# A change to a kernel

A Trainium2 kernel in raw Bass. Each change is traced through the code before it is run; then its result is given, and at the end why.

## The inputs

The reference program's inputs, by name, type and shape:

~~~text
L0_attn_x: float32 [4, 1024, 256]
L0_attn_norm1_w: float32 [256]
L0_attn_Wx: float32 [256, 256]
L0_attn_Wy: float32 [256, 256]
L0_attn_conv_w: float32 [4, 256]
L0_attn_conv_b: float32 [256]
L0_attn_Wi: float32 [256, 256]
L0_attn_Wa: float32 [256, 256]
L0_attn_lam: float32 [256]
L0_attn_Wo: float32 [256, 256]
L0_attn_norm2_w: float32 [256]
L0_attn_Wg: float32 [256, 1024]
L0_attn_Wu: float32 [256, 1024]
L0_attn_Wd: float32 [1024, 256]
L0_ffn_W1: float32 [256, 1024]
L0_ffn_b1: float32 [1024]
L0_ffn_W2: float32 [1024, 256]
L0_ffn_b2: float32 [256]
~~~

## The kernel

This version passes the check below. Parts that the changes do not touch are left out, as marked.

~~~python
from contextlib import ExitStack
import concourse.bass as bass
from concourse import mybir
FP32 = mybir.dt.float32
FP32R = mybir.dt.float32r
ACT = mybir.ActivationFunctionType
ALU = mybir.AluOpType
P = 128
T = 512
TT = T // P
TAPS = 4
LOOKBACK = TAPS - 1
# ... lines 13 to 19 left out
DMA = 16
def griffin_mlp_kernel(nc, x, norm1_w, Wx, Wy, conv_w, conv_b, Wi, Wa, lam, Wo, norm2_w, Wg, Wu, Wd,
                       W1, b1, W2, b2, out):
    B, S, D = x.shape
    H = Wg.shape[1]
    KD = D // P
    KH = H // P
    PAIRS = TT // 2
    CHUNKS = B * S // T
# ... lines 29 to 33 left out
    with ctx:
# ... lines 35 to 39 left out
        w_hi, w_lo = {}, {}
        for n, w in dram.items():
            w_hi[n] = sb(f"w_{n}_hi", [P, w.shape[0] // P, w.shape[1]], FP32R)
            w_lo[n] = sb(f"w_{n}_lo", [P, w.shape[0] // P, w.shape[1]], FP32R)
        WIDTH = KD * H
        raw_of = {}
        with nc.sbuf_tensor("first_tT", [P, 2, KD, T], FP32) as raw:
            first_tT = [raw[:, c, :, :] for c in range(2)]
        with nc.sbuf_tensor("raw_2", [P, WIDTH], FP32) as raw:
            raw_of["2"] = raw[:, :]
# ... lines 50 to 53 left out
        with nc.sbuf_tensor("raw_xyai", [P, 4, KD * D], FP32) as raw:
            for at, n in enumerate("xyai"):
                raw_of[n] = raw[:, at, :]
# ... lines 57 to 62 left out
        with nc.sbuf_tensor("raw_o", [P, KD * D], FP32) as raw:
            raw_of["o"] = raw[:, :]
        h1.append(sb("h1_1", [P, TT, D]))
        with nc.sbuf_tensor("raw_1", [P, WIDTH], FP32) as raw:
            raw_of["1"] = raw[:, :]
        rows = [sb(f"row{i}", [P, TT, D]) for i in range(2)]
        normed = sb("normed", [P, TT, D])
# ... lines 70 to 74 left out
        with nc.sbuf_tensor("raw_gud", [P, 3, WIDTH], FP32) as raw:
            for at, n in enumerate("gud"):
                raw_of[n] = raw[:, at, :]
# ... lines 78 to 83 left out
        VECS = {"n1": 0, "cb": 2, "lam": 4, "n2": 6, "cw": 8, "b1": 16}
# ... lines 85 to 103 left out
        GATE, UP, DOWN, SECOND, MIX = 0, 1, 2, 4, 6
        def vec(name, m):
            return vecs[:, VECS[name] + m:VECS[name] + m + 1]
        pieces = {"x": 2, "y": 2, "a": 1, "i": 1, "o": 1, "g": 2, "u": 2, "d": 2, "1": 2, "2": 2}
        def piece(ap, n, k):
            width = KD * dram[n].shape[1] * (dram[n].shape[0] // D) // pieces[n]
            return ap[:, k * width:(k + 1) * width]
        def flat(tensor):
            return tensor[:, :, :].rearrange("p k n -> p (k n)")
        def pair_of(tile, q):
            return tile[:, 2 * q:2 * q + 2, :].rearrange("p t d -> p (t d)")
        def gate_bank(r):
            return psum[SECOND] if r in (1, 3, 5) else psum[GATE]
# ... lines 117 to 132 left out
        def step_bank(i):
            return psum[(GATE, UP, MIX, MIX + 1)[i % 4]][:, 0:T // 2]
# ... lines 135 to 138 left out
        w_loaded = {n: sem(f"w_{n}_loaded") for n in dram}
        hi_split = {n: sem(f"w_{n}_hi_split") for n in dram}
        lo_split = {n: sem(f"w_{n}_lo_split") for n in dram}
# ... lines 142 to 150 left out
        x0_loaded = [sem(f"x0_loaded{q}") for q in range(PAIRS)]
# ... lines 152 to 171 left out
        tanh_a_ready = sem("tanh_a_ready")
# ... lines 173 to 189 left out
        rms2_rstd = sem("rms2_rstd")
        u_ready = sem("u_ready")
        xh_ready = sem("xh_ready")
        uT_done = sem("uT_done")
# ... lines 194 to 227 left out
        def _(sync):
            def load_x(c):
                sync.dma_start(xs[c % 2][:, :, :],
                               x_dram[c:c + 1, :, :, :].rearrange("c p t d -> (c p) t d")
                               ).then_inc(x_loaded[c % 2], DMA)
            def load_first_x(q):
                sync.dma_start(xs[0][:, 2 * q:2 * q + 2, :],
                               x_dram[0:1, :, 2 * q:2 * q + 2, :].rearrange("c p t d -> (c p) t d")
                               ).then_inc(x0_loaded[q], DMA)
            def load_w(n):
                kt = dram[n].shape[0] // P
                sync.dma_start(raw_of[n].rearrange("p (k n) -> p k n", k=kt),
                               dram[n].rearrange("(k p) n -> p k n", p=P)).then_inc(w_loaded[n], DMA)
            def store_out(c):
                for q in range(PAIRS):
                    sync.wait_ge(out_ready, 4 * c + 2 * q + 2)
                    at = c * PAIRS + q
                    sync.dma_start(out_dram[at:at + 1, :, :, :].rearrange("c p t d -> (c p) t d"),
                                   rows[c % 2][:, 2 * q:2 * q + 2, :]).then_inc(out_stored[c % 2], DMA)
            for q in range(PAIRS):
                load_first_x(q)
            for src, name, n in ((norm1_w, "n1", KD), (conv_b, "cb", KD), (lam, "lam", KD),
                                 (norm2_w, "n2", KD), (b1, "b1", KH)):
                sync.dma_start(vec_rows[VECS[name]:VECS[name] + n, :],
                               src.rearrange("(k p) -> k p", p=P)).then_inc(vecs_loaded, DMA)
            sync.dma_start(vec_rows[VECS["cw"]:VECS["cw"] + TAPS * KD, :],
                           conv_w.rearrange("t (k p) -> (t k) p", p=P)).then_inc(vecs_loaded, DMA)
# ... lines 255 to 259 left out
            sync.dma_start(b2_rows[:, :], b2.partition_broadcast(P)).then_inc(b2_loaded, DMA)
# ... lines 261 to 270 left out
            for tiles in (slice(0, 2), slice(2, 3), slice(3, 4)):
                sync.wait_ge(out_ready, TT * LAST + tiles.stop)
                at = LAST * PAIRS + tiles.start // 2
                cols = slice(tiles.start % 2, (tiles.stop - 1) % 2 + 1)
                sync.dma_start(out_dram[at:at + 1, :, cols, :].rearrange("c p t d -> (c p) t d"),
                               rows[LAST % 2][:, tiles, :]).then_inc(out_stored[LAST % 2], DMA)
            for i in range(2):
                sync.wait_ge(out_stored[i], (CHUNKS // 2 * PAIRS + i) * DMA)
        @block.tensor
        def _(pe):
            def product_step(dst, n, m, k, hi, lo):
                cols = slice(m * P, (m + 1) * P)
                nc.tensor.matmul(dst, w_hi[n][:, k, cols], hi[:, k, :], start=(k == 0), stop=False)
                nc.tensor.matmul(dst, w_hi[n][:, k, cols], lo[:, k, :], start=False, stop=False)
# ... lines 285 to 289 left out
            def product_by_tokens(dst, n, k, hi, lo, start, stop):
                nc.tensor.matmul(dst, hi, w_hi[n][:, k, :], start=start, stop=False, skip_group_check=True)
                nc.tensor.matmul(dst, hi, w_lo[n][:, k, :], start=False, stop=False, skip_group_check=True)
                return nc.tensor.matmul(dst, lo, w_hi[n][:, k, :], start=False, stop=stop, skip_group_check=True)
# ... lines 294 to 299 left out
            def transposed_by_pairs(src, c, ready, done, bank, fillers):
                for q in range(PAIRS):
                    pe.wait_ge(ready, 4 * c + 2 * q + 2)
                    for tt in (2 * q, 2 * q + 1):
                        for f in range(KD):
                            last = nc.tensor.transpose(pair_bank(bank, q)[:, f, (tt % 2) * P:(tt % 2 + 1) * P],
                                                       src[:, tt, f * P:(f + 1) * P], ident[:, :])
                    last.then_inc(done, 1)
                    keep_running(fillers[q], SECOND)
# ... lines 309 to 312 left out
            def split_done(*names):
                for n in names:
                    pe.wait_ge(hi_split[n], pieces[n])
                    pe.wait_ge(lo_split[n], pieces[n])
            def transpose_t(c):
                pe.wait_ge(uT_lo_ready, 2 * c)
                pe.wait_ge(t_ready, 4 * c + 4)
                transposed(normed, tT_done)
            def raw_weight(n):
                return raw_of[n].rearrange("p (k n) -> p k n", k=KD)
# ... lines 323 to 340 left out
            def first_out(bank):
                for q in range(PAIRS):
# ... lines 343 to 362 left out
            def mix_input(c, bank=MIX):
                for m in range(KD):
                    if bank == MIX:
                        pe.wait_ge(tanh_a_ready, 2 * c + m + 1)
# ... lines 367 to 380 left out
            def transpose_u(c):
                pe.wait_ge(u_ready, 4 * c + 4)
                transposed(normed, uT_done)
# ... lines 384 to 421 left out
            def step_up(i):
# ... lines 423 to 432 left out
                for k in range(KD):
                    nc.tensor.matmul(step_bank(i), w_hi["1"][:, k, cols], x1T_hi[:, k, half(q)], start=(k == 0),
                                     stop=False)
                    nc.tensor.matmul(step_bank(i), w_hi["1"][:, k, cols], x1T_lo[:, k, half(q)], start=False,
# ... lines 437 to 440 left out
            def step_tile(i, tt):
                m = i % KH
                at = step_cols(i).start + tt % 2 * P
                first = m == 0 and (tt % 2 == 0 or tt == TT - 1)
                return product_by_tokens(last_sum(tt), "2", m, hid_hi[:, i % SLOTS, at:at + P],
                                         hid_lo[:, i % SLOTS, at:at + P], first, m == KH - 1)
# ... lines 447 to 455 left out
            def last_second():
# ... lines 457 to 459 left out
                for q in range(PAIRS):
# ... lines 461 to 490 left out
                elif r < UNITS + 2:
                    pe.wait_ge(gelu_ready, UNITS)
                    pe.wait_ge(gu_ready, UNITS)
                    pe.wait_ge(hid_hi_ready, UNITS - LAG_UP)
                else:
                    pe.wait_ge(hid_hi_ready, w - 1)
                product(mlp_bank(w)[:, :], "1", m, x1T_hi, x1T_lo).then_inc(w1_done, 1)
            def mlp_down(w):
                c, m = divmod(w, KH)
                pe.wait_ge(hid_lo_ready, w + 1)
                if m == 0 and c >= 1:
                    pe.wait_ge(s2_ready, 2 * c)
                for tt in range(TT):
                    last = product_by_tokens(half_bank(SECOND, tt), "2", m, hid_hi[:, w % SLOTS, toks(tt)],
                                             hid_lo[:, w % SLOTS, toks(tt)], m == 0 and tt % 2 == 0, m == KH - 1)
                last.then_inc(e_done, 1)
            def units(r):
# ... lines 508 to 518 stand in the diff
                    split_done("a", "i")
                    mix_decay(1)
                    mix_input(1)
                if r == 6:
                    pe.wait_ge(t_ready, 12)
                    transposed(normed, tT_done, bank=SECOND)
                if r == KH - 1:
                    split_done("o")
                    mix_out(1)
                    down(r - 1)
                    down(r)
                    split_done("x")
                    mix_x(2, [0])
                    transposed_by_pairs(normed, 1, u_ready, uT_done, SECOND, (0, 0))
                    mix_x(2, [1])
            def round_of(r):
                p, m = divmod(r, KH)
                n = p + 1
# ... lines 537 to 567 left out
            def keep_running(times, bank):
                for _ in range(times):
                    nc.tensor.matmul(psum[bank][:, 0:P], ident[:, :], ident[:, :], start=True, stop=True)
            pe.wait_ge(ident_ready, 1)
            keep_running(8, SECOND)
            pe.wait_ge(vecs_loaded, 6 * DMA)
            nc.tensor.transpose(psum[UP][:, 0:NV], vec_rows[:, :], ident[0:NV, 0:NV]).then_inc(vecs_transposed, 1)
            keep_running(1, SECOND)
            transposed_by_pairs(normed, 0, t_ready, tT_done, MIX, (2, 3))
            pe.wait_ge(w_loaded["x"], DMA)
            first_x(0)
            keep_running(7, SECOND)
            pe.wait_ge(vecs_ready, 1)
            pe.wait_ge(w_loaded["a"], DMA)
            first_decay(GATE)
            pe.wait_ge(w_loaded["i"], DMA)
            raw_product(SECOND, "i", xb, wi_done)
            pe.wait_ge(tap_done, 2)
            pe.wait_ge(t_ready, 8)
            transposed(normed, tT_done)
# ... lines 588 to 601 stand in the diff
                round_of(r)
            down(UNITS - 1)
            last_second()
        @block.scalar
        def _(act):
            def square_first_x():
                for q in range(PAIRS):
                    act.wait_ge(x0_loaded[q], DMA)
                    for tt in (2 * q, 2 * q + 1):
                        last = nc.scalar.activation(flat(decay)[:, tt * D:(tt + 1) * D], xs[0][:, tt, :], ACT.Square,
                                                    accum_out=ss1[:, tt:tt + 1])
                    last.then_inc(x_squared, 1)
            def square_x(c):
                act.wait_ge(x_loaded[c % 2], (c // 2 + c % 2) * DMA)
                act.wait_ge(rms1_ms, x_squares(c - 1))
                if c >= 2:
                    act.wait_ge(h_ready, 2 if c == 2 else 2 * c)
                for tt in range(TT):
                    last = nc.scalar.activation(flat(decay)[:, tt * D:(tt + 1) * D], xs[c % 2][:, tt, :], ACT.Square,
                                                accum_out=ss1[:, tt:tt + 1])
                last.then_inc(x_squared, 1)
            def third_norm_t():
                act.wait_ge(uT_done, 2)
                act.wait_ge(rms1_rstd, x_squares(2))
                for tt in range(TT):
                    nc.scalar.activation(normed[:, tt, :], xs[0][:, tt, :], ACT.Copy,
# ... lines 628 to 632 left out
            def split_hi_by_pairs(dst, c, bank, done, ready):
                for q in range(PAIRS):
                    act.wait_ge(done, 2 * c + q + 1)
                    nc.scalar.activation(dst[:, :, half(q)], pair_bank(bank, q), ACT.Copy).then_inc(ready, 1)
            def conv_start(c, m):
# ... lines 638 to 642 left out
                nc.scalar.activation(xb[:, m, :], psum[MIX + m][:, :], ACT.Identity, bias=vec("cb", m),
                                     scale=vec("cw", LOOKBACK * KD + m)).then_inc(tap_done, 1)
# ... lines 645 to 648 left out
            def tanh_decay(c, bank=MIX):
                act.wait_ge(x_squared, x_squares(2 if c == 1 else max(c, 1)))
                for m in range(KD):
                    act.wait_ge(wa_done, 2 * c + m + 1)
                    nc.scalar.activation(decay[:, m, :], psum[bank + m][:, :], ACT.Tanh,
                                         scale=0.5).then_inc(tanh_a_ready, 1)
# ... lines 655 to 661 left out
            def exp_decay(c):
                for m in range(KD):
                    act.wait_ge(tanh_a_ready, 2 * c + m + 1)
                    nc.scalar.activation(decay[:, m, :], decay[:, m, :], ACT.Exp, bias=half_c[:, m:m + 1],
# ... lines 666 to 680 left out
            def gelu_y(c, bank=MIX):
                if c == 1:
                    act.wait_ge(wo_done, PAIRS)
# ... lines 684 to 689 left out
            def square_h1(c):
                act.wait_ge(rms2_ms, h1_squares(c - 1))
                for tt in range(TT):
                    act.wait_ge(h1_ready, 2 * c + tt // 2 + 1)
                    last = nc.scalar.activation(flat(inp)[:, tt * D:(tt + 1) * D], h1[c % 2][:, tt, :], ACT.Square,
                                                accum_out=ss2[:, tt:tt + 1])
                last.then_inc(h1_squared, 1)
            def square_first_h1(c):
                if c:
                    act.wait_ge(rms2_ms, h1_squares(c - 1))
                for q in range(PAIRS):
                    act.wait_ge(h1_ready, 2 * c + q + 1)
                    for tt in (2 * q, 2 * q + 1):
                        last = nc.scalar.activation(flat(inp)[:, tt * D:(tt + 1) * D], h1[c][:, tt, :], ACT.Square,
                                                    accum_out=ss2[:, tt:tt + 1])
                    last.then_inc(h1_squared, 1)
            def first_norm_u(c):
                act.wait_ge(tT_done, 4 + 2 * c)
                for q in range(PAIRS):
                    act.wait_ge(rms2_rstd, 2 * c + q + 1)
                    for tt in (2 * q, 2 * q + 1):
                        nc.scalar.activation(normed[:, tt, :], h1[c][:, tt, :], ACT.Copy,
                                             scale=rstd2[:, tt:tt + 1]).then_inc(u_ready, 1)
# ... lines 713 to 718 left out
            def relu(w):
# ... lines 720 to 724 left out
                nc.scalar.activation(hid_raw[:, w % SLOTS, :], bank[:, :], ACT.Relu,
                                     bias=vec("b1", m)).then_inc(relu_ready, 1)
                if w >= SLOTS:
                    act.wait_ge(e_done, w - SLOTS + 1)
                nc.scalar.activation(hid_hi[:, w % SLOTS, :], bank[:, :], ACT.Relu,
                                     bias=vec("b1", m)).then_inc(hid_hi_ready, 1)
            def step_relu(i):
# ... lines 732 to 736 left out
                nc.scalar.activation(hid_raw[:, i % SLOTS, step_cols(i)], step_bank(i), ACT.Relu,
                                     bias=vec("b1", i % KH)).then_inc(step_relu_ready, 1)
# ... lines 739 to 742 left out
                nc.scalar.activation(hid_hi[:, i % SLOTS, step_cols(i)], step_bank(i), ACT.Relu,
                                     bias=vec("b1", i % KH)).then_inc(step_hi_ready, 1)
            def weight_hi(n, norm=None, ks=None):
                act.wait_ge(w_loaded[n], DMA)
                for k in range(pieces[n]) if ks is None else ks:
                    dst, src = piece(flat(w_hi[n]), n, k), piece(raw_of[n], n, k)
                    if norm:
                        ins = nc.scalar.activation(dst, src, ACT.Copy, scale=vec(norm, k))
                    else:
                        ins = nc.scalar.activation(dst, src, ACT.Copy)
                    ins.then_inc(hi_split[n], 1)
            def units(r):
                return 0 <= r < UNITS
            def first_period(r):
                n = 1
                gelu_gate(r)
                if r == 0:
                    weight_hi("a")
                    weight_hi("i")
                    weight_hi("1", ks=[0])
                if r == 1:
                    weight_hi("1", ks=[1])
                    weight_hi("o")
                    xb_hi(n, [0])
                    weight_hi("2", ks=[0])
                    xb_hi(n, [1])
# ... lines 769 to 777 stand in the diff
                    square_decay(n)
                    act.preload_act_table(ACT.Gelu_apprx_tanh)
                if r == 4:
                    gate_scale(n)
                    act.preload_act_table(ACT.Gelu_apprx_tanh)
                if r == 5:
                    third_norm_t()
                if r == 6:
                    hy_hi(n)
                if r == 7:
                    act.wait_ge(lo_split["2"], pieces["2"])
                    split_hi(tT_hi, tT_done, tT_hi_ready, 2, bank=SECOND)
                    square_first_h1(n)
                    first_norm_u(n)
                    split_hi_by_pairs(uT_hi, n, SECOND, uT_done, uT_hi_ready)
            def round_of(r):
                p, m = divmod(r, KH)
# ... lines 795 to 818 left out
                if mixing:
                    if m == 7:
                        split_hi(uT_hi, uT_done, uT_hi_ready, n)
                if units(r - LAG_UP):
                    relu(r - LAG_UP)
                if mixing:
                    if m == 0:
                        conv_start(n, 0)
                    if m == 4:
                        gate_scale(n)
                        act.preload_act_table(ACT.Gelu_apprx_tanh)
                    if m == 6 and n + 1 < CHUNKS:
                        square_x(n + 1)
            square_first_x()
            act.wait_ge(vecs_transposed, 1)
            nc.scalar.activation(vecs[:, :], psum[UP][:, 0:NV], ACT.Copy).then_inc(vecs_ready, 1)
            act.wait_ge(vecs_ready, 1)
            nc.scalar.activation(sp[:, 0, :], vecs[:, VECS["lam"]:VECS["lam"] + KD], ACT.Abs).then_inc(lam_abs, 1)
            act.wait_ge(lam_abs, 1)
            nc.scalar.activation(sp[:, 1, :], sp[:, 0, :], ACT.Exp, scale=-1.0).then_inc(lam_exp, 1)
            act.wait_ge(tT_done, 1)
            for f in range(KD):
                nc.scalar.activation(first_tT[0][:, f, half(0)], pair_bank(MIX, 0)[:, f, :], ACT.Copy,
                                     scale=vec("n1", f)).then_inc(first_tT_ready, 1)
# ... lines 843 to 849 stand in the diff
            tanh_input(0, bank=SECOND)
# ... lines 851 to 865 stand in the diff
            for r in range(KH, UNITS):
                round_of(r)
            for w in (UNITS - KH - 2, UNITS - KH - 1):
                relu(w)
            for q in range(PAIRS):
                act.wait_ge(x1T_done, 2 * LAST + q + 1)
                nc.scalar.activation(x1T_hi[:, :, half(q)], pair_bank(MIX, q), ACT.Copy).then_inc(x1T_hi_ready, 1)
            for i in range(STEPS):
                step_relu(i)
        @block.vector
        def _(dve):
            def split_lo(dst, hi, hi_ready, ready, c, bank=MIX):
                for f in range(KD):
                    dve.wait_ge(hi_ready, 2 * c + f + 1)
                    nc.vector.tensor_tensor(dst[:, f, :], psum[bank + f][:, :], hi[:, f, :].bitcast(FP32),
                                            ALU.subtract).then_inc(ready, 1)
            def split_lo_by_pairs(dst, hi, c, bank, hi_ready, ready):
                for q in range(PAIRS):
# ... lines 884 to 886 left out
            def first_norm_t():
                for q in range(PAIRS):
                    dve.wait_ge(rms1_rstd, q + 1)
                    for tt in (2 * q, 2 * q + 1):
                        nc.vector.tensor_scalar(normed[:, tt, :], xs[0][:, tt, :], rstd1[:, tt:tt + 1], None,
                                                ALU.mult).then_inc(t_ready, 1)
            def squared_decay():
                dve.wait_ge(xtail_saved, 1)
                for m in range(KD):
                    dve.wait_ge(a_ready, m + 1)
                    nc.vector.tensor_tensor(xv[:, m, 0:T], decay[:, m, :], decay[:, m, :],
                                            ALU.mult).then_inc(a_squared, 1)
                    room(0, [m])
            def convolve_half(c, step, m):
                tap = LOOKBACK - 1 - step
                if step == 0:
                    dve.wait_ge(xhead_ready, c + 1)
                    dve.wait_ge(xraw_ready, 2 * c + m + 1)
                    dve.wait_ge(tap_done, 2 * c + m + 1)
                else:
                    dve.wait_ge(taps_added, taps_done(c, step - 1, m))
                nc.vector.scalar_tensor_tensor(
                    xb[:, m, :], xv[:, m, tap:tap + T], vec("cw", tap * KD + m), xb[:, m, :],
                    ALU.mult, ALU.add).then_inc(taps_added, 1)
            def convolve(c, step):
                for m in range(KD):
                    convolve_half(c, step, m)
# ... lines 914 to 923 left out
            def gated_input(c, ms=range(KD)):
                for m in ms:
                    dve.wait_ge(tanh_i_ready, 2 * c + m + 1)
                    nc.vector.scalar_tensor_tensor(inp[:, m, :], inp[:, m, :], 1.0, xb[:, m, :], ALU.add,
                                                   ALU.mult).then_inc(ix_ready, 1)
            def scan_input(c, m):
                dve.wait_ge(gate_ready, 2 * c + m + 1)
                dve.wait_ge(ix_ready, 2 * c + m + 1)
                nc.vector.tensor_tensor(inp[:, m, :], inp[:, m, :], xv[:, m, 0:T], ALU.mult).then_inc(b_ready, 1)
            def scan(c, m):
# ... lines 934 to 937 left out
                nc.vector.tensor_tensor_scan(xv[:, m, 0:T], decay[:, m, :], inp[:, m, :],
                                             0.0 if begins else h_last[:, m:m + 1],
                                             ALU.mult, ALU.add).then_inc(h_ready, 1)
            def gated(c, ms=range(KD)):
                for m in ms:
# ... lines 943 to 945 left out
                    nc.vector.tensor_tensor(gy[:, m, :], gy[:, m, :], xv[:, m, 0:T],
                                            ALU.mult).then_inc(hy_ready, 1)
# ... lines 948 to 952 left out
            def add_mix(c, q, bank=MIX):
                dve.wait_ge(wo_done, 2 * c + q + 1)
                nc.vector.tensor_tensor(pair_of(h1[c % 2], q), psum[bank + q][:, :], pair_of(xs[c % 2], q),
                                        ALU.add).then_inc(h1_ready, 1)
# ... lines 957 to 967 left out
            def normalise(c, i, q, ready):
                row = rows[c % 2]
                dve.wait_ge(ln_rstd_ready[i], 2 * c + q + 1)
                for tt in (2 * q, 2 * q + 1):
                    nc.vector.tensor_scalar(row[:, tt, :], row[:, tt, :], ln_mv[i][:, tt, 0:1],
                                            ln_rstd[i][:, tt:tt + 1], ALU.subtract, ALU.mult).then_inc(ready, 1)
            def first_sum(c):
                dve.wait_ge(d_done, 8 * c + 8)
                dve.wait_ge(xh_ready, 2 * c + 2)
                if c >= 2:
                    dve.wait_ge(out_stored[c % 2], c // 2 * PAIRS * DMA)
                for q in range(PAIRS):
                    nc.vector.tensor_tensor(pair_of(rows[c % 2], q), psum[DOWN + q][:, :], pair_of(h1[c % 2], q),
                                            ALU.add).then_inc(s1_ready, 1)
            def second_sum(c):
                dve.wait_ge(e_done, 8 * c + 8)
                dve.wait_ge(b2_added, 4 * c + 4)
                for q in range(PAIRS):
                    total = pair_of(rows[c % 2], q)
                    nc.vector.tensor_tensor(total, psum[SECOND + q][:, :], total,
                                            ALU.add).then_inc(s2_ready, 1)
            def gate_times_up(r):
                dve.wait_ge(gelu_ready, r + 1)
                dve.wait_ge(up_done, r + 1)
                nc.vector.tensor_tensor(gu_raw[:, r % SLOTS, :], up_bank(r)[:, :], gu_raw[:, r % SLOTS, :],
                                        ALU.mult).then_inc(gu_ready, 1)
# ... lines 994 to 1006 left out
            def last_tile_sum(tt):
                total = rows[LAST % 2][:, tt, :]
                dve.wait_ge(tile_e_done, tt - 1)
                nc.vector.tensor_tensor(total, last_sum(tt), total, ALU.add).then_inc(s2_ready, 1)
# ... lines 1011 to 1014 left out
            def last_tile_norm(tt):
                total = rows[LAST % 2][:, tt, :]
                dve.wait_ge(ln_rstd_ready[1], 2 * LAST + tt)
                nc.vector.tensor_scalar(total, total, ln_mv[1][:, tt, 0:1], ln_rstd[1][:, tt:tt + 1],
                                        ALU.subtract, ALU.mult).then_inc(out_ready, 1)
            def weight_lo(n, norm=None, ks=None):
                for k in range(pieces[n]) if ks is None else ks:
                    dve.wait_ge(hi_split[n], k + 1)
                    dst, src = piece(flat(w_lo[n]), n, k), piece(raw_of[n], n, k)
                    hi = piece(flat(w_hi[n]), n, k).bitcast(FP32)
                    if norm:
                        ins = nc.vector.scalar_tensor_tensor(dst, src, vec(norm, k), hi, ALU.mult, ALU.subtract)
                    else:
                        ins = nc.vector.tensor_tensor(dst, src, hi, ALU.subtract)
                    ins.then_inc(lo_split[n], 1)
# ... lines 1030 to 1036 left out
            def first_period(r):
# ... lines 1038 to 1042 left out
                if r == 0:
                    convolve_half(n, 1, 0)
                if r == 1:
                    convolve_half(n, 2, 0)
                if r == 2:
                    weight_lo("a")
                if r == 3:
                    weight_lo("y", "n1")
# ... lines 1051 to 1057 left out
                if r == 0:
                    convolve_half(n, 1, 1)
                if r == 1:
                    convolve_half(n, 2, 1)
                    xb_lo(n)
                if r == 2:
                    weight_lo("i")
                    weight_lo("x", "n1")
                if r == 3:
                    weight_lo("1")
                    weight_lo("2")
                    weight_lo("d", ks=[1])
                    weight_lo("o")
                if r == 4:
                    for k in range(KD):
                        scan_input(n, k)
                    scan(n, 0)
                if r == 5:
                    scan(n, 1)
                    gated(n, [1])
                if r == 7:
                    add_mix(n, 1)
                    split_lo(tT_lo, tT_hi, tT_hi_ready, tT_lo_ready, 0, bank=SECOND)
                    first_sum(0)
                    statistics(0, 0, 0, s1_ready)
                    split_lo_by_pairs(uT_lo, uT_hi, 1, SECOND, uT_hi_ready, uT_lo_ready)
                    statistics(0, 0, 1, s1_ready)
            def round_of(r):
# ... lines 1086 to 1098 stand in the diff
                    normalise(s, 1, 0, out_ready)
                    normalise(s, 1, 1, out_ready)
                if m == 5 and mixing:
                    scan_both(n)
                if m == 6 and mixing:
                    for q in range(PAIRS):
                        add_mix(n, q)
                if units(r):
                    gate_times_up(r)
# ... lines 1108 to 1114 stand in the diff
                    if m == 4:
                        gated_input(n)
                    if m == 5:
                        gated(n)
                        hy_lo(n)
                    if m == 7:
                        split_lo(uT_lo, uT_hi, uT_hi_ready, uT_lo_ready, n)
                if m == 3 and second:
                    statistics(s, 1, 0, s2_ready)
# ... lines 1124 to 1133 stand in the diff
                    first_sum(f)
                    statistics(f, 0, 0, s1_ready)
                    statistics(f, 0, 1, s1_ready)
                if m == 3 and second:
                    statistics(s, 1, 1, s2_ready)
                if units(r - LAG_UP):
                    hidden_lo(r - LAG_UP)
            steps = 0
            def lam_stepped(ins):
                nonlocal steps
                steps += 1
                ins.then_inc(lam_step, 1)
                dve.wait_ge(lam_step, steps)
            first_norm_t()
            dve.wait_ge(vecs_ready, 1)
            dve.wait_ge(tT_done, 2)
            for f in range(KD):
                nc.vector.tensor_scalar(first_tT[0][:, f, half(1)], pair_bank(MIX, 1)[:, f, :], vec("n1", f), None,
                                        ALU.mult).then_inc(first_tT_ready, 1)
            lams = vecs[:, VECS["lam"]:VECS["lam"] + KD]
            e, z, s, poly = (sp[:, i, :] for i in (1, 2, 3, 4))
            dve.wait_ge(lam_exp, 1)
            lam_stepped(nc.vector.tensor_scalar(z, e, 2.0, None, ALU.add))
            lam_stepped(nc.vector.reciprocal(s, z))
            lam_stepped(nc.vector.tensor_tensor(s, s, e, ALU.mult))
            lam_stepped(nc.vector.tensor_tensor(z, s, s, ALU.mult))
            lam_stepped(nc.vector.tensor_scalar(poly, z, 1.0 / 17.0, None, ALU.mult))
            for odd in range(15, 5, -2):
                lam_stepped(nc.vector.scalar_tensor_tensor(poly, poly, 1.0 / odd, z, ALU.add, ALU.mult))
            for m in range(KD):
                for step in range(LOOKBACK):
                    convolve_half(0, step, m)
            for odd in range(5, 1, -2):
                lam_stepped(nc.vector.scalar_tensor_tensor(poly, poly, 1.0 / odd, z, ALU.add, ALU.mult))
            lam_stepped(nc.vector.scalar_tensor_tensor(poly, poly, 1.0, s, ALU.add, ALU.mult))
# ... lines 1169 to 1174 stand in the diff
            for f in range(KD):
                nc.vector.tensor_scalar(first_tT[1][:, f, :], psum[MIX + f][:, :], vec("n1", f), None,
                                        ALU.mult).then_inc(first_tT_ready, 1)
# ... lines 1178 to 1188 stand in the diff
            weight_lo("d", ks=[0])
            for r in range(KH):
                first_period(r)
            for r in range(KH, UNITS):
                round_of(r)
            dve.wait_ge(d_done, UNITS)
            dve.wait_ge(xh_ready, 2 * CHUNKS)
            dve.wait_ge(out_stored[LAST % 2], LAST // 2 * PAIRS * DMA)
            for q in range(PAIRS):
                nc.vector.tensor_tensor(pair_of(rows[LAST % 2], q), psum[DOWN + q][:, :], pair_of(h1[LAST % 2], q),
                                        ALU.add).then_inc(s1_ready, 1)
                statistics(LAST, 0, q, s1_ready)
            hidden_lo(UNITS - KH - 2)
            normalise(LAST, 0, 0, x1_ready)
            normalise(LAST, 0, 1, x1_ready)
            hidden_lo(UNITS - KH - 1)
            for q in range(PAIRS):
# ... lines 1206 to 1208 left out
            for i in range(STEPS):
# ... lines 1210 to 1216 left out
                if i == 10:
# ... lines 1218 to 1220 left out
                    nc.vector.tensor_tensor(total, psum[DOWN][:, :], total, ALU.add).then_inc(s2_ready, 1)
# ... lines 1222 to 1230 left out
        def _(pool):
            def first_rms(c, ss, squared, ms_done, rstd, rstd_ready):
                for q in range(PAIRS):
                    tiles = slice(2 * q, 2 * q + 2)
                    pool.wait_ge(squared, 2 * c + q + 1)
                    nc.gpsimd.tensor_scalar(rstd[:, tiles], ss[:, tiles], 1.0 / D, RMS_EPS, ALU.mult,
                                            ALU.add).then_inc(ms_done, 1)
# ... lines 1238 to 1240 left out
            def rms(count, ss, squared, ms_done, rstd, rstd_ready):
                pool.wait_ge(squared, count)
                nc.gpsimd.tensor_scalar(rstd[:, :], ss[:, :], 1.0 / D, RMS_EPS, ALU.mult,
                                        ALU.add).then_inc(ms_done, 1)
                pool.wait_ge(ms_done, count)
                nc.gpsimd.tensor_tensor(rstd[:, :], rstd[:, :], minus_half[:, :], ALU.pow).then_inc(rstd_ready, 1)
            def norm_t(c):
                if c == 1:
                    pool.wait_ge(tT_done, 2)
                elif c >= 2:
                    pool.wait_ge(uT_done, 2 * c)
                pool.wait_ge(rms1_rstd, x_squares(c))
                for tt in range(TT):
                    nc.gpsimd.tensor_scalar(normed[:, tt, :], xs[c % 2][:, tt, :], rstd1[:, tt:tt + 1], 0.0,
                                            ALU.mult, ALU.add).then_inc(t_ready, 1)
# ... lines 1256 to 1267 left out
            def norm_u(c):
                rms(h1_squares(c), ss2, h1_squared, rms2_ms, rstd2, rms2_rstd)
                pool.wait_ge(tT_done, 2 * c + 2)
                pool.wait_ge(rms2_rstd, h1_squares(c))
                for tt in range(TT):
                    nc.gpsimd.tensor_scalar(normed[:, tt, :], h1[c % 2][:, tt, :], rstd2[:, tt:tt + 1], 0.0,
                                            ALU.mult, ALU.add).then_inc(u_ready, 1)
            def add_x_h1(c):
                pool.wait_ge(u_ready, 4 * c + 4)
                for q in range(PAIRS):
                    total = pair_of(h1[c % 2], q)
                    nc.gpsimd.tensor_tensor(total, total, pair_of(xs[c % 2], q), ALU.add).then_inc(xh_ready, 1)
            def ln_scale(c, i, q):
                pool.wait_ge(mv_done[i], 2 * c + q + 1)
                pair_rstd = ln_rstd[i][:, 2 * q:2 * q + 2]
                nc.gpsimd.tensor_scalar(pair_rstd, ln_mv[i][:, 2 * q:2 * q + 2, 1], 1.0, LN_EPS, ALU.mult,
                                        ALU.add).then_inc(ve_done[i], 1)
                pool.wait_ge(ve_done[i], 2 * c + q + 1)
                nc.gpsimd.tensor_tensor(pair_rstd, pair_rstd, minus_half[:, 0:2],
                                        ALU.pow).then_inc(ln_rstd_ready[i], 1)
            def add_b2(c):
                row = rows[c % 2]
                pool.wait_ge(x1T_done, 2 * c + 2)
                for tt in range(TT):
                    nc.gpsimd.tensor_tensor(row[:, tt, :], row[:, tt, :], b2_rows[:, :],
                                            ALU.add).then_inc(b2_added, 1)
            def gate_hi(r):
                pool.wait_ge(gu_ready, r + 1)
                if r >= SLOTS:
# ... lines 1297 to 1308 stand in the diff
                mixing, first, second = n < CHUNKS, 0 <= f < CHUNKS, 0 <= s < CHUNKS
                if p == 0:
                    gate_hi(r)
                    if r == 3:
                        rms(x_squares(2), ss1, x_squared, rms1_ms, rstd1, rms1_rstd)
                    if r == 7:
# ... lines 1315 to 1320 stand in the diff
                    if m == 1:
# ... lines 1322 to 1328 stand in the diff
                    for q in range(PAIRS):
                        ln_scale(s, 1, q)
                if m == 3 and first:
                    add_b2(f)
                if mixing:
                    if m == 6:
                        norm_u(n)
                        if n + 1 < CHUNKS:
                            rms(x_squares(n + 1), ss1, x_squared, rms1_ms, rstd1, rms1_rstd)
                    if m == 7:
                        if n + 1 < CHUNKS:
                            norm_t(n + 1)
                        add_x_h1(n)
            nc.gpsimd.memset(ident[:, :], 0.0).then_inc(ident_zero, 1)
            nc.gpsimd.memset(minus_half[:, :], -0.5)
            pool.wait_ge(ident_zero, 1)
            nc.gpsimd.affine_select(out=ident[:, :], in_=ident[:, :], compare_op=ALU.not_equal, fill=1.0,
                                    base=0, pattern=[[-1, P]], channel_multiplier=1).then_inc(ident_ready, 1)
            head(0)
            first_rms(0, ss1, x_squared, rms1_ms, rstd1, rms1_rstd)
            pool.wait_ge(t_ready, 4)
            rms(x_squares(1), ss1, x_squared, rms1_ms, rstd1, rms1_rstd)
            norm_t(1)
# ... lines 1352 to 1362 stand in the diff
                ln_scale(LAST, 0, q)
            add_b2(LAST)
            for q in range(PAIRS):
                ln_scale(LAST - 1, 1, q)
            ln_scale(LAST, 1, 0)
            for tt in (2, 3):
                pool.wait_ge(mv_done[1], 2 * LAST + tt)
                tile_rstd = ln_rstd[1][:, tt:tt + 1]
                nc.gpsimd.tensor_scalar(tile_rstd, ln_mv[1][:, tt:tt + 1, 1], 1.0, LN_EPS, ALU.mult,
                                        ALU.add).then_inc(ve_done[1], 1)
                pool.wait_ge(ve_done[1], 2 * LAST + tt)
                nc.gpsimd.tensor_tensor(tile_rstd, tile_rstd, minus_half[:, 0:1],
                                        ALU.pow).then_inc(ln_rstd_ready[1], 1)
_INS = ["L0_attn_x", "L0_attn_norm1_w", "L0_attn_Wx", "L0_attn_Wy", "L0_attn_conv_w", "L0_attn_conv_b",
        "L0_attn_Wi", "L0_attn_Wa", "L0_attn_lam", "L0_attn_Wo", "L0_attn_norm2_w", "L0_attn_Wg",
        "L0_attn_Wu", "L0_attn_Wd", "L0_ffn_W1", "L0_ffn_b1", "L0_ffn_W2", "L0_ffn_b2"]
_OUTS = [((4, 1024, 256), "float32")]
# ... lines 1380 to 1397 left out
~~~

## The check

Each version is built for the chip and then run in the instruction-level simulator with its race detector on. The run must end, and the outputs must be finite and agree with the reference within bounds. A version can fail by a data race, a semaphore race, a deadlock, NaN or inf, wrong values, a read of memory that it has not written, or a refusal by the build. The simulator fills memory that was never written with NaN and refuses most reads of bytes that still belong to an earlier tile.

## Change 1, to the kernel above

~~~diff
--- before.py
+++ after.py
@@ -508,11 +508,9 @@
                 return 0 <= r < UNITS
             def first_period(r):
                 gate_up(r)
-                if r == 1:
-                    pe.wait_ge(hi_split["d"], pieces["d"])
-                    pe.wait_ge(lo_split["d"], 1)
-                if r == 5:
-                    pe.wait_ge(lo_split["d"], pieces["d"])
+                if r in (1, 5):
+                    pe.wait_ge(hi_split["d"], 1 + r // 5)
+                    pe.wait_ge(lo_split["d"], 1 + r // 5)
                 if 1 <= r < KH - 1:
                     down(r - 1)
                 if r == 3:
@@ -588,14 +586,12 @@
             pe.wait_ge(w_loaded["y"], DMA)
             raw_product(DOWN, "y", first_tT[0], wy_done)
             first_x(1)
-            pe.wait_ge(tanh_a_ready, KD)
-            keep_running(4, GATE)
             pe.wait_ge(w_loaded["o"], DMA)
             pe.wait_ge(tanh_i_ready, KD)
             first_out(SECOND)
             pe.wait_ge(gy_ready, KD)
             raw_product(DOWN, "y", first_tT[1], wy_done)
-            transposed_by_pairs(normed, 0, u_ready, uT_done, GATE, (3, 5))
+            transposed_by_pairs(normed, 0, u_ready, uT_done, GATE, (0, 5))
             for r in range(KH):
                 first_period(r)
             for r in range(KH, UNITS):
@@ -769,9 +765,11 @@
                 if r == 2:
                     weight_hi("x", "n1")
                     weight_hi("y", "n1")
+                    weight_hi("d", ks=[1])
                 if r == 3:
                     weight_hi("2", ks=[1])
                     square_x(2)
+                    act.preload_act_table(ACT.Exp)
                     tanh_decay(n)
                     exp_decay(n)
                     tanh_input(n)
@@ -843,7 +841,7 @@
             conv_start(0, 0)
             conv_start(0, 1)
             square_x(1)
-            weight_hi("g", "n2", ks=[0])
+            weight_hi("g", "n2")
             tanh_decay(0, bank=GATE)
             act.wait_ge(consts_ready, 1)
             exp_decay(0)
@@ -851,15 +849,14 @@
             gate_scale(0)
             act.preload_act_table(ACT.Gelu_apprx_tanh)
             gelu_y(0, bank=DOWN)
-            weight_hi("g", "n2", ks=[1])
-            weight_hi("u", "n2", ks=[0])
+            weight_hi("u", "n2")
             conv_start(1, 0)
             conv_start(1, 1)
             square_first_h1(0)
-            weight_hi("u", "n2", ks=[1])
             first_norm_u(0)
             split_hi_by_pairs(uT_hi, 0, GATE, uT_done, uT_hi_ready)
             gelu_y(1, bank=DOWN)
+            weight_hi("d", ks=[0])
             act.wait_ge(lo_split["g"], pieces["g"])
             for r in range(KH):
                 first_period(r)
@@ -1086,13 +1083,11 @@
                 p, m = divmod(r, KH)
                 n, f, s = p + 1, p - 1, p - 2
                 mixing, first, second = n < CHUNKS, 0 <= f < CHUNKS, 0 <= s < CHUNKS
-                if m == 1 and first:
+                if r == KH or m == 1 and f >= 1 and first:
                     normalise(f, 0, 0, x1_ready)
                     normalise(f, 0, 1, x1_ready)
                 if m == 2 and first:
                     split_lo(x1T_lo, x1T_hi, x1T_hi_ready, x1T_lo_ready, f)
-                if m == 2 and p == 1:
-                    convolve(n, 2)
                 if m == 3 and second:
                     second_sum(s)
                 if m == 4 and second:
@@ -1108,7 +1103,11 @@
                 if mixing:
                     if m == 0 and p >= 2:
                         split_lo(tT_lo, tT_hi, tT_hi_ready, tT_lo_ready, n - 2)
-                    if m == 1:
+                    if r == KH:
+                        convolve_half(n, 0, 0)
+                    if r == KH + 1:
+                        convolve_half(n, 1, 0)
+                    if m == 1 and p >= 2:
                         convolve(n, 0)
                     if m == 2:
                         xb_lo(n)
@@ -1124,10 +1123,14 @@
                 if units(r):
                     gate_lo(r)
                 if mixing:
-                    if m == 1:
+                    if r == KH:
+                        convolve_half(n, 0, 1)
+                    if r == KH + 1:
+                        convolve_half(n, 1, 1)
+                        convolve(n, 2)
+                    if m == 1 and p >= 2:
                         convolve(n, 1)
-                        if p > 1:
-                            convolve(n, 2)
+                        convolve(n, 2)
                     if m == 4:
                         room(n)
                 if m == 0 and f >= 1 and first:
@@ -1169,6 +1172,7 @@
             lam_stepped(nc.vector.tensor_scalar(z, lams, 0.0, -0.5 * C_CONST, ALU.max, ALU.mult))
             nc.vector.scalar_tensor_tensor(half_c[:, :], poly, -C_CONST, z, ALU.mult,
                                            ALU.add).then_inc(consts_ready, 1)
+            weight_lo("g", "n2", ks=[0])
             squared_decay()
             gated_input(0, [0])
             dve.wait_ge(tT_done, 4)
@@ -1178,11 +1182,13 @@
             gated_input(0, [1])
             scan_both(0)
             gated(0)
+            weight_lo("g", "n2", ks=[1])
             add_mix(0, 0, bank=SECOND)
             convolve_half(1, 0, 0)
             add_mix(0, 1, bank=SECOND)
+            dve.wait_ge(rms2_rstd, 1)
             convolve_half(1, 0, 1)
-            weight_lo("g", "n2")
+            dve.wait_ge(rms2_rstd, 2)
             weight_lo("u", "n2", ks=[0])
             split_lo_by_pairs(uT_lo, uT_hi, 0, GATE, uT_hi_ready, uT_lo_ready)
             weight_lo("u", "n2", ks=[1])
@@ -1297,12 +1303,6 @@
                     pool.wait_ge(d_done, r - SLOTS + 1)
                 nc.gpsimd.tensor_scalar(gu_hi[:, r % SLOTS, :], gu_raw[:, r % SLOTS, :], 1.0, 0.0, ALU.mult,
                                         ALU.add).then_inc(gu_hi_ready, 1)
-            def weight_hi(n, norm=None, ks=None):
-                pool.wait_ge(w_loaded[n], DMA)
-                for k in range(pieces[n]) if ks is None else ks:
-                    nc.gpsimd.tensor_scalar(piece(flat(w_hi[n]), n, k), piece(raw_of[n], n, k),
-                                            vec(norm, k) if norm else 1.0, 0.0,
-                                            ALU.mult, ALU.add).then_inc(hi_split[n], 1)
             def round_of(r):
                 p, m = divmod(r, KH)
                 n, f, s = p + 1, p - 1, p - 2
@@ -1315,6 +1315,9 @@
                         first_rms(n, ss2, h1_squared, rms2_ms, rstd2, rms2_rstd)
                         add_x_h1(n)
                     return
+                if r == KH:
+                    for q in range(PAIRS):
+                        ln_scale(0, 0, q)
                 if mixing:
                     if m == 0:
                         head(n)
@@ -1322,7 +1325,7 @@
                         tail(n)
                 if r < UNITS:
                     gate_hi(r)
-                if m == 0 and first:
+                if m == 0 and f >= 1 and first:
                     for q in range(PAIRS):
                         ln_scale(f, 0, q)
                 if m == 3 and second:
@@ -1352,11 +1355,9 @@
             tail(0)
             head(1)
             first_rms(0, ss2, h1_squared, rms2_ms, rstd2, rms2_rstd)
-            weight_hi("d")
+            add_x_h1(0)
             tail(1)
             pool.wait_ge(b2_loaded, DMA)
-            add_x_h1(0)
-            pool.wait_ge(lo_split["u"], pieces["u"])
             for r in range(UNITS):
                 round_of(r)
             for q in range(PAIRS):
~~~

### Trace

1. Hunks in order.
- PE `first_period`: waits on `hi_split["d"]`/`lo_split["d"]` become 1 at r=1 and 2 at r=5.
- PE prologue: `pe.wait_ge(tanh_a_ready, KD)` and `keep_running(4, GATE)` go; fillers (3,5) become (0,5), bank SECOND.
- ACT r==2: adds `weight_hi("d", ks=[1])`; r==3 adds an Exp table preload.
- ACT prologue: both pieces of g, then both of u, move earlier; `weight_hi("d", ks=[0])` is added after `gelu_y(1)`.
- DVE `round_of`: `normalise(0,...)` moves to r==KH; chunk 2's taps spread over r=8 and r=9.
- DVE prologue: g's lo pieces move earlier; two `rms2_rstd` waits are added.
- Pool: `weight_hi` is deleted, `ln_scale(0,0,q)` moves to the head of r==KH, `add_x_h1(0)` goes before `tail(1)`, and the wait on `lo_split["u"]` goes.

2. Split of d. H = 1024 by the unit counts (`8 * c + 8`), so KH = 8. `piece` gives width 2·256·4/2 = 1024 elements, which is four k-tiles. Piece 0 holds k 0..3, piece 1 holds k 4..7. `down(r - 1)` uses k=0 at r=1, k=3 at r=4 and k=4 at r=5. At r=1 the PE waits `1 + 1 // 5` = 1, and at r=5 it waits `1 + 5 // 5` = 2. Each tile is covered at its first use. At r=7 `down(6)` and `down(7)` use piece 1, covered since r=5.

3. Who produces those counts? ACT adds 1 before the loop and 1 at r=2; Pool no longer adds any, so the semaphore has one incrementer. DVE `weight_lo("d", ks=[0])` waits 1 and stands just before its loop; `weight_lo("d", ks=[1])` at r==3 waits 2. Does a cycle form? ACT reaches d[0] after `gelu_y(1)`, which needs the second y product on PE; that product is issued before the u transposes and does not need d. ACT then waits `lo_split["g"]` = 2, and DVE issues both g pieces before `weight_lo("d", ks=[0])`. At r=2 nothing that ACT waits for needs d's piece 1. PE first blocks on d at r=1, after `gate_up(1)`. There is no cycle.

4. Raw d bytes under later tensors. The overlays of lines 78 to 83 are left out. DVE already read raw d piece 1 at r=3, and the new hi read at r=2 precedes it through `hi_split`. Piece 0's hi also precedes its lo read. Any overwrite placed after the lo split is therefore after the hi read too. Operands are legal: a Copy ACTIVATE from SBUF into an FP32R tensor, the form already used for "1".

5. Removed tanh wait. Can PE overwrite GATE or UP while `tanh_decay(0, bank=GATE)` reads? The filler that wrote GATE there is gone as well. PE's next printed write to these banks is the u transpose. Before it PE waits `tanh_i_ready, KD`; on ACT, `exp_decay(0)` waits `tanh_a_ready` 1 and 2 before `tanh_input(0)`. The read is finished by semaphore, so the explicit wait was redundant.

6. Filler in SECOND. For q=0 it is now none. For q=1, `u_ready` = 4 implies both h1 pairs were squared after `h1_ready` = 2, so `add_mix` has finished reading SECOND and SECOND+1. No collision.

7. Removed Pool wait on `lo_split["u"]`. Suppose `gu_hi` lies over raw u (the layout is not shown). `gate_hi(0)` waits `gu_ready` = 1, raised by DVE's `gate_times_up(0)`. DVE issues `weight_lo("u", ks=[1])` earlier on the same queue, and the Trainium skill's PSUM page calls VectorE's queue strict FIFO. Issue order alone is not taken as enough: `gate_times_up` also waits `up_done`, from PE's product with `w_lo["u"]`, whose wait in `gate_up` is not printed. The product cannot be right without those bytes, and both routes point the same way. Only the printed part, FIFO plus the completion increment of a later DVE instruction, carries the verdict.

8. New DVE waits on `rms2_rstd`. DVE issues `add_mix(0,0)` and `add_mix(0,1)` first, giving `h1_ready` = 2. ACT gets through `weight_hi("u")` and `conv_start(1,*)` to `square_first_h1(0)`, giving `h1_squared` 1, 2. Pool runs `first_rms(0, ss2, ...)` after `head(1)`, as `convolve_half(1,0,0)` already requires. Counts 1 and 2 then arrive, if the unprinted lines of `first_rms` add one per q, as `first_norm_u`'s `2 * c + q + 1` expects. None of these needs DVE work behind the wait.

9. g and u. `weight_lo("g", ks=[0])` comes after `consts_ready`, so `exp_decay(0)` is not held by it. It waits for ACT's `weight_hi("g")`, which sits before `tanh_decay(0)` and waits only for the same DMA as before plus `square_x(1)`. `vecs_ready` was awaited by DVE earlier, so `vec("n2", k)` is written.

10. `add_x_h1(0)` earlier. It waits `u_ready` = 4, so all four readings of h1[0] by `first_norm_u` are complete, and `add_mix`'s reads of xs[0] precede that. Is `u_ready` held up by the now later `tail(1)`? Its printed chain is h1, squares and rstd, with `conv_start(1,*)` ahead on ACT; chunk 1's own tail is taken from data that `conv_start` produces, so it lies downstream. The waits at the top of `conv_start` are left out.

11. `normalise(0)` at r=8. It waits `ln_rstd_ready[0]` 1 and 2. Pool now does `ln_scale(0,0,q)` ahead of `gate_hi(8)`; had it stayed behind, `gu_ready` = 9 would have closed a cycle, since `gate_times_up(8)` follows the normalise. `mv_done[0]` = 2 comes from DVE's r=7 statistics. Pool leaves r=7 through `add_x_h1(1)`, needing `u_ready` = 8, which ACT's r=7 supplies. For f≥1 both conditions keep their old places, and r=KH is excluded by f≥1 on Pool, so nothing is counted twice.

12. Chunk 2 taps. The order was (0,0),(0,1),(1,0),(1,1),(2,0),(2,1) as (step, m). Now r=8 does (0,0), then (0,1) after `gate_lo(8)`; r=9 does (1,0), then (1,1), then `convolve(2,2)`. The sequence is identical, so `taps_added` counts still fit. The waits `xhead_ready` 3 and `tap_done` 5 and 6 need Pool's `head(2)`, placed before `gate_hi(8)`, and ACT's `conv_start(2,·)`. The MIX input was made at PE's r=7 by `mix_x(2, [0])` and `mix_x(2, [1])`. Could ACT reach `conv_start(2,1)` only at r=9? Its place is not printed. Even then `gelu_gate(9)` would need earlier unit work, and DVE's `gate_times_up(8)` and `gate_lo(8)` are issued before the wait for half 1. No cycle is visible. For p≥2 (n=3, and the last n=7) the order is unchanged.

13. The Exp preload changes no data; the following Tanh shares that set, by the Trainium skill's ScalarE page on table sets.

14. Weighing: no fault found. The riskiest access is Pool's first `gu_hi` write without the u wait, closed by `pool.wait_ge(gu_ready, r + 1)`; the next risk is the r=8 wait on `conv_start(2,1)`, whose place is unseen. The forecast is that the version passes.

Verdict before the run: it passes the check (chance of passing: 85 in 100).

### Result

The version passed the check. It also gave the right result on a Trainium2 chip.

## Why change 1 passed

A near version deadlocked:

~~~text
DeadlockException: Deadlock detected!
simulate(): machine quiescent with 5 timeline(s) still parked — deadlock:
  Core 0: ACT waits for PE, PE waits for ACT.
  Core 0: ACT is stuck at I-4260 (EventSemaphore, just before kernel.py:715): gate_done (Sem189) is 2 and must be >= 3. PE I-280 (Matmult, kernel.py:285) would add 1, but comes 19 instructions after I-260, where PE is stuck; 61 more instructions would add to it.
  Core 0: PE is stuck at I-260 (EventSemaphore, just before kernel.py:291): w_d_hi_split (Sem119) is 1 and must be >= 2. ACT I-4269 (Activation, kernel.py:750) would add 1, but comes 6 instructions after I-4260, where ACT is stuck.
[cut]
~~~

From that version to this one:

~~~diff
--- before.py
+++ after.py
@@ -509,9 +509,7 @@
             def first_period(r):
                 gate_up(r)
-                if r == 1:
-                    pe.wait_ge(hi_split["d"], pieces["d"])
-                    pe.wait_ge(lo_split["d"], 1)
-                if r == 5:
-                    pe.wait_ge(lo_split["d"], pieces["d"])
+                if r in (1, 5):
+                    pe.wait_ge(hi_split["d"], 1 + r // 5)
+                    pe.wait_ge(lo_split["d"], 1 + r // 5)
                 if 1 <= r < KH - 1:
                     down(r - 1)
~~~

The easiest place to break is the hand-over of d. The change moves d's hi split from Pool to ACT, and ACT makes piece 1 only at r == 2, by `weight_hi("d", ks=[1])`, after that period's `gelu_gate(r)`. PE must therefore not demand piece 1 at r = 1. The line that keeps this right is `pe.wait_ge(hi_split["d"], 1 + r // 5)`: it asks for 1 at r = 1 and 2 at r = 5. One piece is 1024 elements, four of d's eight k-tiles, so `down(0)` to `down(3)` need only piece 0, and `down(4)` at r = 5 is the first to need piece 1.

The near version kept `pe.wait_ge(hi_split["d"], pieces["d"])` at r = 1. Its message shows PE at I-260 with `w_d_hi_split` at 1, needing 2, while ACT at I-4260 needs `gate_done` 3. The missing increment is ACT I-4269, six instructions behind the wait; the third gate product comes from PE I-280, behind I-260. Each waits on the other. In the kernel before the change the wait for 2 was safe because Pool made both pieces by `weight_hi("d")` before its unit loop. The rule, from code and message, is that a wait's count must be reachable without later work of the waiter.

The trace in hindsight. The forecast was right. Steps 2 and 3 decided it: the counts 1 and 2 match the first use of k = 0 and k = 4, and nothing that ACT's r = 2 work waits for needs d's piece 1.

Step 1 is inexact where it says that both pieces of g and both of u move earlier on ACT. The diff moves only the second piece of each ahead: g's first piece still follows `square_x(1)`, and u's first piece still follows `gelu_y(0, bank=DOWN)`. Its "bank SECOND" is right for the fillers, which `keep_running(fillers[q], SECOND)` writes; GATE is the bank of the transposes.

Steps 4, 7, 8, 10 and 12 rested partly on left-out lines: overlays, the wait in `gate_up`, the tail of `first_rms`, the waits of `conv_start` and its place for half 1. The pass settles those doubts for the simulator; the chip run gave the right result.

To carry over. When a weight split moves onto an engine that does part of it inside the unit loop, check that each consumer's wait count at each round is reached by increments issued before anything that needs that consumer's next product.
